# A change to a kernel

A Trainium2 kernel in raw Bass. Each change is traced through the code before it is run; then its result is given, and at the end why.

## The inputs

The reference program's inputs, by name, type and shape:

~~~text
x: float32 [16, 56, 128]
ctx_1024: float32 [16, 1500, 128]
mask_Bx1xSxS2_if1: int32 [16, 1, 56, 1500]
g_xattn: float32 [2]
g_ffn: float32 [2]
L0_xattn_Wv: float32 [8, 8]
L0_xattn_Wk: float32 [8, 8]
L0_xattn_Wq: float32 [8, 8]
L0_xattn_Wo: float32 [128, 128]
L0_xattn_bo: float32 [128]
L0_ffn_gate_w: float32 [128, 8]
L0_ffn_sh_gate: float32 [128, 256]
L0_ffn_sh_up: float32 [128, 256]
L0_ffn_sh_down: float32 [256, 128]
L0_ffn_rt_gate: float32 [8, 128, 256]
L0_ffn_rt_up: float32 [8, 128, 256]
L0_ffn_rt_down: float32 [8, 256, 128]
L1_xattn_Wq: float32 [1024, 128]
L1_xattn_bq: float32 [1024]
L1_xattn_Wkv: float32 [2048, 128]
L1_xattn_bkv: float32 [2048]
L1_xattn_Wo: float32 [128, 1024]
L1_xattn_bo: float32 [128]
L1_ffn_w_gate: float32 [512, 128]
L1_ffn_w_up: float32 [512, 128]
L1_ffn_w_down: float32 [128, 512]
~~~

## The kernel

This version passes the check below. Parts that the changes do not touch are left out, as marked.

~~~python
import concourse.bass as bass
from concourse import mybir
from contextlib import ExitStack
import math
import struct
F32 = mybir.dt.float32
F16 = mybir.dt.float16
BF16 = mybir.dt.bfloat16
I32 = mybir.dt.int32
ALU = mybir.AluOpType
ACT = mybir.ActivationFunctionType
AX = mybir.AxisListType
def wait(engine, semaphore, value):
    if not isinstance(value, int) or value > 0:
        engine.wait_ge(semaphore, value)
def flamingo_kernel(nc, x, ctx_in, mask, g_xattn, g_ffn,
                    wv0, wk0, wq0, wo0, bo0, gate_w, sh_gate, sh_up, sh_down, rt_gate, rt_up, rt_down,
                    wq1, bq1, wkv1, bkv1, wo1, bo1, w_gate, w_up, w_down, out):
    B, S, E = x.shape
    S2 = ctx_in.shape[1]
    H = 16
# ... lines 22 to 25 left out
    ROWS = H * S
    NTOK = B * S
    TT = NTOK // 128
    HALF = NTOK // 2
# ... lines 30 to 41 left out
    NE = gate_w.shape[1]
    INNER0 = sh_gate.shape[1]
    IC = INNER0 // 128
    INNER1 = w_gate.shape[0]
    JC = INNER1 // 128
# ... lines 47 to 51 left out
    W_SCALE = 2.0 ** 8
    ROUND = 1.5 * 2.0 ** 23
    LAST = B // 2 - 1
    EARLY = (B - 2) * S // 128
    ctx = ExitStack()
    with ctx:
# ... lines 58 to 60 left out
        def sem(name):
            if name not in sems:
                sems[name] = ctx.enter_context(nc.semaphore(name))
            return sems[name]
        ident = sb("ident", [128, 128])
# ... lines 66 to 75 left out
        expert_row = sb("expert_row", [NE, NE, 128], F16)
        x_tok = sb("x_tok", [128, TT, E])
        x_norm = sb("x_norm", [128, TT, E])
        x_norm_t = sb("x_norm_t", [128, NTOK])
# ... lines 80 to 82 left out
        block_t = sb("block_t", [128, NTOK])
        gates = sb("gates", [128, 4])
        tanh_g = sb("tanh_g", [128, 4])
# ... lines 86 to 92 left out
        logits = sb("logits", [128, TT, NE])
# ... lines 94 to 96 left out
        one_hot = sb("one_hot", [128, TT, NE])
        one_hot_t = sb("one_hot_t", [NE, NTOK], F16)
# ... lines 99 to 107 left out
        ident_b = sb("ident_b", [128, 128], BF16)
# ... lines 109 to 124 left out
        at = [0]
        def carve(shape, dt=F32):
            size = 1
            for n in shape[1:]:
                size *= n
            words = size if dt in (F32, I32) else (size + 1) // 2
            t = region[0:shape[0], at[0]:at[0] + words]
            at[0] += words
            assert at[0] <= REGION, at[0]
            if dt is not F32:
                t = t.bitcast(dt)
            if len(shape) > 2:
                dims = [f"d{n}" for n in range(len(shape) - 1)]
                t = t.rearrange(f"p ({' '.join(dims)}) -> p {' '.join(dims)}", **dict(zip(dims, shape[1:])))
            return t
# ... lines 140 to 153 left out
        at[0] = split_at
# ... lines 155 to 165 left out
        at[0] = before_p0
# ... lines 167 to 173 left out
        at[0] = 0
# ... lines 175 to 181 left out
        g_split = carve([128, NE + 1, 2, INNER0], F16)
        u_split = carve([128, NE + 1, 2, INNER0], F16)
        scores_dead = at[0]
        d_split = carve([128, NE + 1, 2, IC, 128], F16)
        at[0] = 0
        q1 = carve([128, 2, B, ROWS], F16)
# ... lines 188 to 196 left out
        before_p1 = at[0]
        p1 = [carve([128, 2, KC, 128 * (b - a)], F16) for a, b in GROUPS1]
        u1 = carve([128, 2, ROWS])
        at[0] = before_p1
        a1_w = carve([128, H, 128])
        xs_split = carve([128, 2, NTOK], F16)
        xn_split = carve([128, 2, NTOK], F16)
        x_exp = [carve([128, 2, 512], F16) for _ in range(2)]
# ... lines 205 to 211 stand in the diff
        tern_words = words // 2
        halves1 = [t.bitcast(F16).rearrange("p (n c k) -> p n c k", n=2, c=KC)
                   for t in (u_flat[:, tern_words:tern_words + KC * 128], wg_sb[:].rearrange("p n j h -> p (n j h)"))]
        w_tern, w_tern_t = (t.bitcast(BF16).rearrange("p (n j h) -> p n j h", n=3, j=JC)
                            for t in (g_flat[:, words:words + words // 2], u_flat[:, 0:words // 2]))
        at[0] = 0
        xq = carve([128, TT, E], BF16)
# ... lines 219 to 227 left out
        bank = ctx.enter_context(nc.psum_tensor("bank", [128, 8, 512], F32))
        U_BANK = 7
        T_BANK = 6
        def score_banks1(par, t):
            first = 3 * ((t + par) % 2)
# ... lines 233 to 276 left out
        def wait_apart(engine, name, *waits):
            for semaphore, count in waits:
                wait(engine, semaphore, count)
            engine.sem_inc(sem(f"passed_{name}"), 1)
# ... lines 281 to 288 left out
        def per_use(b, par, n):
            if isinstance(b, int):
                return ((b - par) // 2 + 1) * n
# ... lines 292 to 299 stand in the diff
            return bank[:, T_BANK, 128 * (t % 4):128 * (t % 4 + 1)]
        def late_turned(t):
            return bank[:, 7, 128:256]
        LATE_AT = 3
        assert EARLY == TT - 1
        def in_bank_7(t):
# ... lines 306 to 336 left out
        def sync_keep(sp, b, par, third):
            if third == 0:
                wait_apart(sp, "sp", (sem("pv_done1"), 4 * (b - 1)))
            part = slice(4 * third, 4 * third + 4)
# ... lines 341 to 343 left out
        def sync_turn1(sp, b, par, t):
            grp = 0 if t < GROUPS1[1][0] else 1
            first = GROUPS1[grp][0]
# ... lines 347 to 365 left out
        def _(sp):
# ... lines 367 to 423 left out
            sp.wait_ge(sem("w_tern"), 3)
# ... lines 425 to 450 left out
        def pool_rstd(pool, number, tiles_before, tiles):
            a, z = tiles
            pool.wait_ge(sem("ln_var"), tiles_before + z - a)
            pool.tensor_scalar(rstd[:, a:z], mean_var[:, a:z, 1], EPS, None, ALU.add).then_inc(sem("ln_eps"), 1)
            pool.wait_ge(sem("ln_eps"), number + 1)
            pool.tensor_tensor(rstd[:, a:z], rstd[:, a:z], half_neg[:, a:z], ALU.pow).then_inc(sem("ln_rstd"), 1)
# ... lines 457 to 461 left out
        def _(pool):
# ... lines 463 to 537 left out
            def layer0(b, par, first, last):
# ... lines 539 to 550 left out
                if isinstance(b, int) and b >= B - 2:
                    pool.wait_ge(sem("in_ffn0"), 16 * 5)
                    w = (g_w, u_w)[b - (B - 2)]
                    pool.tensor_scalar(w[:], w[:], W_SCALE, None, ALU.mult).then_inc(sem("gu_scaled"), 1)
# ... lines 555 to 564 stand in the diff
            pool_rstd(pool, 1, TT, (0, TT))
            pool.wait_ge(sem("ln_norm"), 2 * TT)
            low_weights(1)
            low_weights(2)
# ... lines 569 to 585 stand in the diff
                    pool_high1(pool, b, par, t)
            batches(pool, layer1)
            pool_rstd(pool, 4, 3 * TT, (0, EARLY))
            pool_rstd(pool, 5, 3 * TT + EARLY, (EARLY, TT))
        def pe_norm_t(pe, layer):
            pe.wait_ge(sem("ln_norm"), TT * (layer + 1))
            wait(pe, sem("const"), 1)
# ... lines 593 to 595 left out
        def pe_block_turn(pe, ready, tiles, where, name="block_ready"):
            pe.wait_ge(sem(name), ready)
            for t in tiles:
                pe.transpose(where(t), block_t[:, 128 * t:128 * (t + 1)], ident[:]).then_inc(sem("block_turned"), 1)
        def pe_norm_half(pe, tiles):
            pe.wait_ge(sem("ln_norm"), TT * 2 + tiles[-1] + 1)
            for t in tiles:
                pe.transpose(in_bank_7(t), x_norm[:, t, :], ident[:]).then_inc(sem("ln_turned"), 1)
# ... lines 604 to 681 left out
                pe.wait_ge(sem("residual"), 2 * TT + (4 if t == 3 else EARLY))
# ... lines 683 to 700 left out
                pe.wait_ge(sem("residual"), 2 * TT + 4)
# ... lines 702 to 712 left out
        def pe_pv1(pe, b, par, grp, first, end):
            a, z = GROUPS1[grp]
            cols = 128 * (z - a)
# ... lines 716 to 729 left out
        def _(pe):
# ... lines 731 to 738 left out
            for n in range(2 * H):
                h, half = n // 2, n % 2
# ... lines 741 to 818 left out
            pe.wait_ge(sem("residual"), TT)
# ... lines 820 to 822 left out
            pe_norm_t(pe, 1)
# ... lines 824 to 866 stand in the diff
            for k in range(8):
# ... lines 868 to 925 stand in the diff
            def layer1(b, par, first, last):
                for t in range(T1):
                    if t < T1 - 1:
                        pe_scores1(pe, b, par, t + 1)
                    elif not last:
# ... lines 931 to 991 left out
                    pe.wait_ge(sem("residual"), 3 * TT)
# ... lines 993 to 1002 left out
            for t in range(TT):
                if t + 1 < TT:
                    if t + 1 == EARLY:
                        pe.wait_ge(sem("xq_t"), 2)
                    up1(t + 1)
# ... lines 1008 to 1014 stand in the diff
                act.wait_ge(sem("ln_turned"), TT * layer + (4 if n == 0 else TT))
                cols = 512 if n == 0 else NTOK - 512
                act.copy(x_norm_t[:, 512 * n:512 * n + cols], bank[:, n, 0:cols]).then_inc(sem("ln_t"), 1)
        def act_exp0(act, b, par, h, i):
            act.wait_ge(sem("st0"), b * (2 * NP) + (NP * h + i + 1))
            act.activation(p0[:, 2 * i:2 * i + 2, :], ring0("s", h, i)[0:KP, :, 0:HALF_ROWS], ACT.Exp, scale=SCALE0)\
                .then_inc(sem("exp0"), 1)
        def act_u0(act, b, par, h):
# ... lines 1023 to 1026 left out
            act.copy(u_raw[h][:], bank[:, U_BANK, 0:R0]).then_inc(sem("u_raw0"), 1)
# ... lines 1028 to 1041 left out
        def act_high1(act, b, par, t, u):
            grp = 0 if t < GROUPS1[1][0] else 1
            at = t - GROUPS1[grp][0]
# ... lines 1045 to 1063 left out
        def _(act):
# ... lines 1065 to 1069 left out
            act.activation(tanh_g[:], gates[:], ACT.Tanh).then_inc(sem("tanh_g"), 1)
# ... lines 1071 to 1073 left out
            for n in range(2 * H):
                h, half = n // 2, n % 2
# ... lines 1076 to 1078 left out
                if n == 10:
                    act.wait_ge(sem("w0_made"), 3)
                    act.copy(out0_w[:].rearrange("p a e -> p (a e)"), bank[:, 4, :]).then_inc(sem("w0_sb"), 1)
            load_table(ACT.Exp)
            def layer0(b, par, first, last):
                for h in range(2):
                    for i in range(NP):
                        if i == NP - 1 and (h == 1 or not first):
# ... lines 1087 to 1089 left out
                            act_context0(act, b + 1, 1 - par, i // 2, ring0("prep", i // 2))
                        if h == 0 and i == 1 and par == 1 and not (isinstance(b, int) and b < 3):
# ... lines 1092 to 1098 stand in the diff
            act.wait_ge(sem("gu_scaled"), 2)
            act.wait_ge(sem("st0"), B * 2 * NP)
            gu_high(0)
            gu_high(1)
            act_block0(act, B, ring0("spread", 1))
            act.wait_ge(sem("block_done0"), B)
            act.sem_inc(sem("block_ready"), 1)
            gu_high(2)
            act.wait_ge(sem("w1_turned"), 1)
            for n in range(2):
                act.copy(wo1_t[:, 4 * n:4 * n + 4, :].rearrange("p a b -> p (a b)"), bank[:, 3 + n, :]).then_inc(sem("w1_t"), 1)
            def heads_out(dst, two, k, n, name, scale):
                act.activation(dst[:].rearrange("p (k two) e -> p two k e", two=2)[:, two, 4 * k:4 * k + 4, :],
                               bank[:, n, :].rearrange("p (k e) -> p k e", k=4), ACT.Copy, scale=scale).then_inc(sem(name), 1)
            for i, (k, two, n) in enumerate(((0, 0, 7), (0, 1, 2), (1, 0, 0), (1, 1, 1))):
# ... lines 1114 to 1199 stand in the diff
                    if t == 0 and not first:
                        act_inverse1(act, b - 1, 1)
# ... lines 1202 to 1204 left out
                    has_turn = not (first and t == 0)
                    proj = t == T1 - 1 and par == 0 and not first
# ... lines 1207 to 1241 left out
                    act.sem_inc(sem("block_ready"), 1)
# ... lines 1243 to 1245 left out
        def dve_stats(dve, layer, tiles):
            for t in tiles:
                if layer == 0:
                    dve.wait_ge(sem("in_x"), 16)
                else:
                    dve.wait_ge(sem("residual"), TT * (layer - 1) + t + 1)
                dve.bn_stats(stats[:, t, :], x_tok[:, t, :]).then_inc(sem("ln_stats"), 1)
            for t in tiles:
                dve.wait_ge(sem("ln_stats"), TT * layer + t + 1)
                dve.bn_aggr(mean_var[:, t, :], stats[:, t, :]).then_inc(sem("ln_var"), 1)
        def dve_norm(dve, number, tiles):
            dve.wait_ge(sem("ln_rstd"), number + 1)
            for t in tiles:
                dve.tensor_scalar(x_norm[:, t, :], x_tok[:, t, :], mean_var[:, t, 0:1], rstd[:, t:t + 1],
                                  ALU.subtract, ALU.mult).then_inc(sem("ln_norm"), 1)
        def dve_residual(dve, turned, gate, tiles, where):
            dve.wait_ge(sem("block_turned"), turned)
            for t in tiles:
                dve.scalar_tensor_tensor(x_tok[:, t, :], where(t), tanh_g[:, gate:gate + 1], x_tok[:, t, :],
                                         ALU.mult, ALU.add).then_inc(sem("residual"), 1)
        def dve_max0(dve, b, par, t):
# ... lines 1267 to 1269 left out
            dve.tensor_tensor_reduce(out=masked.rearrange("p (a k) -> p a k", a=3),
                                     in0=bank[0:R0, 0:3, 0:4 * KP],
                                     in1=mask_bias[par][:].rearrange("p (a c) k -> p a (c k)", a=3),
                                     scale=-1.0, scalar=3.0e38, op0=ALU.add, op1=ALU.min,
# ... lines 1274 to 1315 left out
        def dve_low1(dve, b, par, t):
# ... lines 1317 to 1320 left out
            half = halves1[(t + par) % 2]
# ... lines 1322 to 1324 left out
        def _(dve):
# ... lines 1326 to 1353 left out
            for n in range(2 * H):
                h, half = n // 2, n % 2
# ... lines 1356 to 1382 left out
                dve_inv0(dve, B - 1, h, ring0("spread", h))
            dve.wait_ge(sem("tanh_g"), 1)
# ... lines 1385 to 1392 stand in the diff
            top_b = top[:].unsqueeze(2).broadcast_to((128, TT, NE))
            id_b = expert_id[:].unsqueeze(1).broadcast_to((128, TT, NE))
            dve.tensor_tensor(is_top[:], logits[:], top_b, ALU.is_equal).then_inc(sem("route"), 1)
            dve.wait_ge(sem("route"), 2)
            dve.tensor_tensor(is_top[:], is_top[:], id_b, ALU.mult).then_inc(sem("route"), 1)
            dve.wait_ge(sem("route"), 3)
            dve.tensor_reduce(first_top[:], is_top[:], AX.X, ALU.min).then_inc(sem("route"), 1)
            dve.wait_ge(sem("route"), 4)
            dve.tensor_tensor(one_hot[:], id_b, first_top[:].unsqueeze(2).broadcast_to((128, TT, NE)),
                              ALU.is_equal).then_inc(sem("one_hot"), 1)
            dve.wait_ge(sem("score_exp"), 1)
            dve.tensor_scalar(score[:], score[:], 1.0, None, ALU.add).then_inc(sem("route"), 1)
            dve.wait_ge(sem("route"), 5)
            dve.reciprocal(score[:], score[:]).then_inc(sem("route"), 1)
            dve.wait_ge(sem("route"), 6)
# ... lines 1408 to 1433 stand in the diff
                    dve.wait_ge(sem("gu_low"), 6)
                if step < 3:
                    dve.tensor_reduce(abs_sum[:, step:step + 1], wg_sb[:, step].rearrange("p a b -> p (a b)"), AX.X, ALU.add,
                                      apply_absolute_value=True).then_inc(sem("w_abs"), 1)
                elif step == 3:
                    dve.wait_ge(sem("w_abs_all"), 1)
                    dve.tensor_scalar(w_mean[:], bank[:, 7, 0:3], 1.0 / (INNER1 * E), 1e-5, ALU.mult, ALU.max)\
                        .then_inc(sem("w_q"), 1)
                    dve.wait_ge(sem("w_q"), 1)
                    dve.reciprocal(w_scale[:], w_mean[:]).then_inc(sem("w_q"), 1)
                    dve.tensor_tensor(down_scale[:], w_mean[:, 2:3], tanh_g[:, 3:4], ALU.mult).then_inc(sem("w_q"), 1)
                    dve.wait_ge(sem("w_q"), 3)
                else:
                    n = (step - 4) // 3
                    w, r = wg_sb[:, n], w_round[:, n]
                    if step % 3 == 1:
                        dve.tensor_scalar(r, w, w_scale[:, n:n + 1], ROUND, ALU.mult, ALU.add).then_inc(sem("w_q"), 1)
                    elif step % 3 == 2:
                        dve.wait_ge(sem("w_q"), 2 * n + 4)
                        dve.tensor_scalar(r, r, -ROUND, 1.0, ALU.add, ALU.min).then_inc(sem("w_q"), 1)
# ... lines 1454 to 1488 stand in the diff
                    dve.memset(half[:, n, :, KP:128], 0.0).then_inc(sem("const_set"), 1)
            dve.memset(lift[:], LIFT).then_inc(sem("const_set"), 1)
            dve.wait_ge(sem("const_set"), 9)
            dve_max1(dve, 0, 0, 0)
            def layer1(b, par, first, last):
                for t in range(T1):
                    nxt = (b, par, t + 1) if t < T1 - 1 else (b + 1, 1 - par, 0)
# ... lines 1496 to 1504 stand in the diff
                    dve_low1(dve, b, par, t)
                    if last and t == 5:
                        dve_stats(dve, 3, range(EARLY))
                    if last and t == T1 - 1:
                        dve_norm(dve, 4, range(EARLY))
            batches(dve, layer1)
            def quantise(call, a, z):
                dve.wait_ge(sem("ln_norm"), 3 * TT + z)
                done = 9 * call
                amax, scale, x = x_amax[:, a:z], x_qscale[:, a:z], x_norm[:, a:z]
                dve.tensor_reduce(amax, x, AX.X, ALU.max, apply_absolute_value=True).then_inc(sem("xq_s"), 1)
                dve.wait_ge(sem("xq_s"), done + 1)
# ... lines 1517 to 1526 left out
                dve.wait_ge(sem("xq_s"), done + 7)
                dve.tensor_scalar(x, x, ROUND, None, ALU.add).then_inc(sem("xq_s"), 1)
                dve.wait_ge(sem("xq_s"), done + 8)
                dve.tensor_scalar(x, x, -ROUND, 127.0, ALU.add, ALU.min).then_inc(sem("xq_s"), 1)
                dve.wait_ge(sem("xq_s"), done + 9)
                dve.tensor_scalar(xq[:, a:z], x, -128.0, None, ALU.max).then_inc(sem("xq"), 1)
            dve_scale1(dve, B - 1, 1, 0)
            quantise(0, 0, EARLY)
            dve_scale1(dve, B - 1, 1, 1)
            def finish(t):
                dve.wait_ge(sem("down1"), t + 1)
                dve.scalar_tensor_tensor(x_tok[:, t, :], bank[:, 6 + t % 2, 0:128], h_deq[:, t:t + 1], x_tok[:, t, :],
# ... lines 1539 to 1545 stand in the diff
                    quantise(1, EARLY, TT)
                dve.wait_ge(sem("up1"), 2 * t + 2)
                dve.wait_ge(sem("silu1"), t + 1)
                a = act1[:, t % 2, :]
                dve.scalar_tensor_tensor(a, bank[:, 2 * (t % 2) + 1, :], x_deq[:, t, 1:2], silu1[:, t % 2, :],
                                         ALU.mult, ALU.mult).then_inc(sem("act1"), 1)
# ... lines 1552 to 1587 left out
~~~

## The check

Each version is built for the chip and then run in the instruction-level simulator with its race detector on. The run must end, and the outputs must be finite and agree with the reference within bounds. A version can fail by a data race, a semaphore race, a deadlock, NaN or inf, wrong values, a read of memory that it has not written, or a refusal by the build. The simulator fills memory that was never written with NaN and refuses most reads of bytes that still belong to an earlier tile.

## Change 1, to the kernel above

~~~diff
--- before.py
+++ after.py
@@ -205,7 +205,10 @@
         hot_mask = [carve([128, 512], F16) for _ in range(2)]
         silu0 = carve([128, 2, 512])
         act0 = carve([128, 2, 512])
-        act_split = [carve([128, 2, 512], F16) for _ in range(3)]
+        act_split = [carve([128, 2, 512], F16) for _ in range(6)]
+        picked = carve([128, E])
+        hot_g = carve([128, TT, NE])
+        shared_g = carve([128, 1])
         g_flat, u_flat = (w[:].rearrange("p e i -> p (e i)") for w in (g_w, u_w))
         words = 3 * JC * 128
         w_round = g_flat[:, 0:words].rearrange("p (n j h) -> p n j h", n=3, j=JC)
@@ -292,8 +295,16 @@
             return (b - par) * (n // 2) + n
         def tern_turned(n):
             return bank[:, 7, :].bitcast(BF16)[:, 512 * (n % 2):512 * (n % 2 + 1)]
-        UNITS0 = 2 * (NE + 1) * IC
         FFN_HALVES = [(0, 512), (512, NTOK)]
+        UNITS0 = [(half, shared, ic) for shared in (True, False) for half in range(2) for ic in range(IC)]
+        THIRDS = (2, 0, 1)
+        PICKS = NE + 1
+        def gate_bank(q):
+            return 1 + 2 * (q % 3)
+        def act_of(shared, half, ic):
+            return act_split[2 * half + ic if shared else 2 * IC + ic]
+        def shared_down():
+            return bank[:, 7, 384:512]
         def in_banks_56(t):
             return bank[:, 5 + t // 4, 128 * (t % 4):128 * (t % 4 + 1)]
         def early_turned(t):
@@ -555,10 +566,11 @@
             batches(pool, layer0)
             divide0(B - 1, 1, 0)
             divide0(B - 1, 1, 1)
-            def low_weights(third):
+            def low_weights(n_third):
+                third = THIRDS[n_third]
                 part = slice(3 * third, 3 * third + 3)
                 for n, (w, split) in enumerate(((g_w, g_split), (u_w, u_split))):
-                    pool.wait_ge(sem("gu_high"), 2 * third + n + 1)
+                    pool.wait_ge(sem("gu_high"), 2 * n_third + n + 1)
                     pool.tensor_tensor(split[:, part, 1, :], w[:, part, :], split[:, part, 0, :], ALU.subtract)\
                         .then_inc(sem("gu_low"), 1)
             low_weights(0)
@@ -569,17 +581,17 @@
             def expert_tokens(r):
                 a, z = FFN_HALVES[r // NE]
                 pool.wait_ge(sem("hot_mask"), r + 1)
-                if r >= 2:
-                    n = (r - 2) + (r - 2) // NE
-                    pool.wait_ge(sem("up0"), 2 * IC * (n + 1))
+                if r - 2 == NE - 1:
+                    pool.wait_ge(sem("up0"), 2 * 3 * IC)
+                elif r >= 2:
+                    pool.wait_ge(sem("x_used"), r - 1 - (1 if r - 2 >= NE else 0))
                 pool.tensor_tensor(x_exp[r % 2][:, :, 0:z - a], xs_split[:, :, a:z],
                                    hot_mask[r % 2][:, 0:z - a].unsqueeze(1).broadcast_to((128, 2, z - a)), ALU.mult)\
                     .then_inc(sem("x_exp"), 1)
             pool.wait_ge(sem("xs_t"), 4)
             for r in range(2 * NE):
-                if r == NE + 6:
-                    pool_rstd(pool, 2, 2 * TT, (0, 4))
                 expert_tokens(r)
+            pool_rstd(pool, 2, 2 * TT, (0, 4))
             pool_rstd(pool, 3, 2 * TT + 4, (4, TT))
             def layer1(b, par, first, last):
                 for t in range(T1):
@@ -824,43 +836,66 @@
             pe.wait_ge(sem("in_ffn0"), 16 * 5)
             pe.wait_ge(sem("ln_t"), 4)
             for t in range(TT):
-                last = pe.matmul(bank[:, 2, NE * t:NE * (t + 1)], x_norm_t[:, 128 * t:128 * (t + 1)],
+                last = pe.matmul(bank[:, 7, NE * t:NE * (t + 1)], x_norm_t[:, 128 * t:128 * (t + 1)],
                                  gate_w_sb[:], start=True, stop=True)
             last.then_inc(sem("logits"), 1)
+            def gate_up(q, e, moving, first, last_e, name):
+                half, shared, ic = UNITS0[q]
+                a, z = FFN_HALVES[half]
+                if first:
+                    wait(pe, sem("act0"), q - 2)
+                for at, w in ((0, g_split), (1, u_split)):
+                    for wl, xl in ((0, 0), (0, 1), (1, 0)):
+                        last = pe.matmul(bank[:, gate_bank(q) + at, 0:z - a], w[:, e, wl, 128 * ic:128 * (ic + 1)], moving[xl],
+                                         start=(first and wl + xl == 0), stop=(last_e and wl == 1))
+                    if last_e:
+                        last.then_inc(sem("up0"), 1)
+                if name is not None:
+                    last.then_inc(sem(name), 1)
+            def shared_unit(q):
+                a, z = FFN_HALVES[UNITS0[q][0]]
+                gate_up(q, NE, [xn_split[:, xl, a:z] for xl in range(2)], True, True, None)
+            def hot_rows(r):
+                half, e = r // NE, r % NE
+                a, z = FFN_HALVES[half]
+                wait(pe, sem("hot_mask"), r)
+                pe.matmul(bank[:, 0, 0:z - a], expert_row[:, e, :], one_hot_t[:, a:z],
+                          start=True, stop=True).then_inc(sem("hot_rows"), 1)
+            def down(t):
+                half = t // 4
+                pe.wait_ge(sem("act_low"), len(UNITS0) - 2 * (1 - half))
+                if t == 0:
+                    pe.wait_ge(sem("d_low"), 3)
+                wait(pe, sem("picked"), PICKS * t)
+                tok = slice(128 * (t % 4), 128 * (t % 4 + 1))
+                for ic in range(IC):
+                    for al, wl in ((0, 0), (0, 1), (1, 0)):
+                        begin, end = ic + al + wl == 0, ic == IC - 1 and al == 1
+                        for k in range(2):
+                            pe.matmul(bank[:, 5 + k, :].rearrange("p (e h) -> p e h", e=4), act_of(False, half, ic)[:, al, tok],
+                                      d_split[:, 4 * k:4 * k + 4, wl, ic, :], start=begin, stop=end)
+                        last = pe.matmul(shared_down(), act_of(True, half, ic)[:, al, tok], d_split[:, NE, wl, ic, :],
+                                         start=begin, stop=end)
+                last.then_inc(sem("down0"), 1)
+            def turn_ternary(pe, n):
+                pe.wait_ge(sem("w_tern"), n + 1)
+                for j in range(JC):
+                    last = pe.transpose(tern_turned(n)[:, 128 * j:128 * (j + 1)], w_tern[:, n, j, :], ident_b[:])
+                last.then_inc(sem("w_turned"), 1)
+            pe.wait_ge(sem("xn_t"), 4)
+            pe.wait_ge(sem("gu_low"), 2)
+            shared_unit(0)
             pe.wait_ge(sem("heads_sb"), 8)
+            shared_unit(1)
             pe.wait_ge(sem("one_hot"), 1)
             for t in range(TT):
-                last = pe.transpose(bank[0:NE, t // 4, 128 * (t % 4):128 * (t % 4 + 1)], one_hot[:, t, :], ident[:])
+                last = pe.transpose(bank[0:NE, 7 * (t // 4), 128 * (t % 4):128 * (t % 4 + 1)], one_hot[:, t, :], ident[:])
             last.then_inc(sem("hot_turned"), 1)
             pe.wait_ge(sem("x_scored"), 1)
             for t in range(TT):
                 last = pe.transpose(in_banks_56(t), x_norm[:, t, :], ident[:])
             last.then_inc(sem("xs_turned"), 1)
-            def hot_rows(n):
-                half, e = n // (NE + 1), n % (NE + 1)
-                if e < NE:
-                    a, z = FFN_HALVES[half]
-                    r = half * NE + e
-                    wait(pe, sem("hot_mask"), r)
-                    pe.matmul(bank[:, 0, 0:z - a], expert_row[:, e, :], one_hot_t[:, a:z],
-                              start=True, stop=True).then_inc(sem("hot_rows"), 1)
-            def down(m):
-                n, ic = m // IC, m % IC
-                half, e = n // (NE + 1), n % (NE + 1)
-                a, z = FFN_HALVES[half]
-                pe.wait_ge(sem("act_low"), m + 1)
-                if m == 0:
-                    pe.wait_ge(sem("d_low"), 3)
-                for wl, al in ((0, 0), (0, 1), (1, 0)):
-                    last = pe.matmul(bank[:, 5 + half, 0:z - a], d_split[:, e, wl, ic, :], act_split[m % 3][:, al, 0:z - a],
-                                     start=(e == 0 and ic == 0 and wl + al == 0), stop=(e == NE and ic == IC - 1 and wl == 1))
-                last.then_inc(sem("down0"), 1)
             pe.wait_ge(sem("hot_t"), 1)
-            def turn_ternary(pe, n):
-                pe.wait_ge(sem("w_tern"), n + 1)
-                for j in range(JC):
-                    last = pe.transpose(tern_turned(n)[:, 128 * j:128 * (j + 1)], w_tern[:, n, j, :], ident_b[:])
-                last.then_inc(sem("w_turned"), 1)
             hot_rows(0)
             for k in range(8):
                 last = pe.matmul(bank[:, 7, 2 * k:2 * k + 2], wk1_sb[:, k, :], bq1_pad[:, k, :], start=True, stop=True)
@@ -868,58 +903,51 @@
                 last = pe.matmul(bank[:, 7, H:H + 1], wo1_t[:, k, :], bv1_col[:, k:k + 1], start=(k == 0), stop=(k == 7))
             last.then_inc(sem("w1_bias"), 1)
             pe.wait_ge(sem("xs_t"), 4)
-            for m in range(UNITS0):
-                n, ic = m // IC, m % IC
-                half, e = n // (NE + 1), n % (NE + 1)
+            shared_unit(2)
+            hot_rows(1)
+            shared_unit(3)
+            for r in range(2 * NE):
+                half, e = r // NE, r % NE
                 a, z = FFN_HALVES[half]
-                if ic == 0:
-                    if n + 1 < 2 * (NE + 1):
-                        hot_rows(n + 1)
-                    if e < NE:
-                        pe.wait_ge(sem("x_exp"), half * NE + e + 1)
-                    if half == 0 and e % 3 == 0:
-                        pe.wait_ge(sem("gu_low"), 2 * (e // 3) + 2)
-                    if n == NE:
-                        pe.wait_ge(sem("xn_t"), 3)
-                wait(pe, sem("act0"), m - 1)
-                for w, at in ((g_split, 0), (u_split, 1)):
-                    for wl, xl in ((0, 0), (0, 1), (1, 0)):
-                        moving = x_exp[(half * NE + e) % 2][:, xl, 0:z - a] if e < NE else xn_split[:, xl, a:z]
-                        last = pe.matmul(bank[:, 1 + 2 * (m % 2) + at, 0:z - a], w[:, e, wl, 128 * ic:128 * (ic + 1)], moving,
-                                         start=(wl + xl == 0), stop=(wl == 1))
-                    last.then_inc(sem("up0"), 1)
-                if m >= 2:
-                    down(m - 2)
-                if m == 5:
+                pe.wait_ge(sem("x_exp"), r + 1)
+                if half == 0 and e in (0, 3):
+                    pe.wait_ge(sem("gu_low"), 2 * (e // 3) + 4)
+                if r + 2 < 2 * NE:
+                    hot_rows(r + 2)
+                moving = [x_exp[r % 2][:, xl, 0:z - a] for xl in range(2)]
+                for ic in range(IC):
+                    gate_up(2 * IC + IC * half + ic, e, moving, e == 0, e == NE - 1,
+                            "x_used" if ic == IC - 1 and e < NE - 1 else None)
+                if r == 2:
                     pe.wait_ge(sem("bias1"), 2)
                     pe.wait_ge(sem("w_abs"), 3)
                     pe.matmul(bank[:, 7, 0:3], ones_f[:], abs_sum[:], start=True, stop=True).then_inc(sem("w_abs_all"), 1)
-                if m == 18:
+                if r == NE - 1:
                     turn_ternary(pe, 0)
                     turn_ternary(pe, 1)
-                if m == 20:
+                if r == NE:
                     pe.wait_ge(sem("w_t"), 2)
                     turn_ternary(pe, 2)
-                if m == UNITS0 // 2 + 5:
+                if r == NE + 1:
                     pe.wait_ge(sem("w_t"), 3)
-                    pe_block_turn(pe, 2, range(4), in_bank_7)
-                if m == UNITS0 // 2 + 15:
-                    pe_norm_half(pe, range(4))
-            down(UNITS0 - 2)
-            down(UNITS0 - 1)
+                if NE + 1 <= r < NE + 5:
+                    down(r - NE - 1)
+            pe_norm_half(pe, range(4))
             for n in range(2 * H):
                 h, half = n % H, n // H
                 if n == 0:
                     pe.wait_ge(sem("ln_t"), 5)
-                    pe.wait_ge(sem("act0"), UNITS0)
-                if n == 4:
-                    pe_block_turn(pe, 3, range(4, TT), in_bank_7)
+                    pe.wait_ge(sem("act0"), len(UNITS0) - 1)
+                if n == 2:
+                    pe.wait_ge(sem("act0"), len(UNITS0))
+                if n in (3, 5, 7):
+                    down(4 + (n - 3) // 2)
                 if n == H:
                     pe_norm_half(pe, range(4, TT))
                     pe.wait_ge(sem("ln_t"), 6)
                 if n >= 4:
                     pe.wait_ge(sem("q1_low"), n - 3)
-                pe.matmul(bank[:, n % 4, 0:HALF], a1_w[:, h, :], x_norm_t[:, HALF * half:HALF * (half + 1)],
+                pe.matmul(bank[:, 1 + n % 4, 0:HALF], a1_w[:, h, :], x_norm_t[:, HALF * half:HALF * (half + 1)],
                           start=True, stop=True).then_inc(sem("q1_made"), 1)
             pe.wait_ge(sem("q1_low"), 2 * H)
             pe_scores1(pe, 0, 0, 0)
@@ -1008,7 +1036,7 @@
                 if t == 0:
                     pe_proj1(pe, B)
                 if t == 1:
-                    pe_block_turn(pe, 4, range(EARLY, TT), late_turned)
+                    pe_block_turn(pe, 2, range(EARLY, TT), late_turned)
                 down1(t)
         def act_norm_t(act, layer):
             for n in range(2):
@@ -1092,7 +1120,8 @@
                             act_block0(act, b - 1, ring0("spread", 0))
             batches(act, layer0)
             act_u0(act, B - 1, 1, 1)
-            def gu_high(third):
+            def gu_high(n_third):
+                third = THIRDS[n_third]
                 part = slice(3 * third, 3 * third + 3)
                 for w, split in ((g_w, g_split), (u_w, u_split)):
                     act.copy(split[:, part, 0, :], w[:, part, :]).then_inc(sem("gu_high"), 1)
@@ -1114,86 +1143,93 @@
                 act.wait_ge(sem("heads_made"), i + 1)
                 heads_out(a1_w, two, k, n, "heads_sb", SCALE1)
             act_norm_t(act, 1)
+            for n, (a, z) in enumerate(FFN_HALVES):
+                act.copy(xn_split[:, 0, a:z], bank[:, n, 0:z - a]).then_inc(sem("xn_t"), 1)
             for i, (k, two, n) in enumerate(((0, 0, 3), (0, 1, 4), (1, 0, 5), (1, 1, 6))):
                 act.wait_ge(sem("heads_made"), i + 5)
                 heads_out(out1_w, two, k, n, "heads_sb", 1.0)
             act.wait_ge(sem("top"), 1)
             act.activation(score[:], top[:], ACT.Exp, scale=-1.0).then_inc(sem("score_exp"), 1)
             load_table(ACT.Silu)
-            act.wait_ge(sem("in_down0"), 32)
-            act.wait_ge(sem("block_ready"), 1)
-            for third in range(3):
+            def silu_out(q):
+                a, z = FFN_HALVES[UNITS0[q][0]]
+                act.wait_ge(sem("up0"), 2 * q + 1)
+                wait(act, sem("act0"), q - 1)
+                act.activation(silu0[:, q % 2, 0:z - a], bank[:, gate_bank(q), 0:z - a], ACT.Silu, scale=1.0 / W_SCALE)\
+                    .then_inc(sem("silu0"), 1)
+            def act_high(q):
+                half, shared, ic = UNITS0[q]
+                a, z = FFN_HALVES[half]
+                act.wait_ge(sem("act0"), q + 1)
+                if half == 1 and not shared:
+                    act.wait_ge(sem("down0"), 4)
+                act.copy(act_of(shared, half, ic)[:, 0, 0:z - a], act0[:, q % 2, 0:z - a]).then_inc(sem("act_high"), 1)
+            def hot_mask_out(r):
+                a, z = FFN_HALVES[r // NE]
+                act.wait_ge(sem("hot_rows"), r + 1)
+                wait(act, sem("x_exp"), r - 1)
+                act.copy(hot_mask[r % 2][:, 0:z - a], bank[:, 0, 0:z - a]).then_inc(sem("hot_mask"), 1)
+            def down_high(third):
                 part = slice(3 * third, 3 * third + 3)
                 act.activation(d_split[:, part, 0].rearrange("p e c h -> p e (c h)"),
                                d_w[:, part].rearrange("p e c h -> p e (c h)"), ACT.Copy, scale=W_SCALE)\
                     .then_inc(sem("d_high"), 1)
+            silu_out(0)
+            silu_out(1)
             act.wait_ge(sem("hot_turned"), 1)
             for n in range(2):
                 cols = 512 if n == 0 else NTOK - 512
-                last = act.copy(one_hot_t[:, 512 * n:512 * n + cols], bank[0:NE, n, 0:cols])
+                last = act.copy(one_hot_t[:, 512 * n:512 * n + cols], bank[0:NE, 7 * n, 0:cols])
             last.then_inc(sem("hot_t"), 1)
             act.wait_ge(sem("xs_turned"), 1)
             for a, z in FFN_HALVES:
                 act.copy(xs_split[:, 0, a:z], bank[:, 5 if a == 0 else 6, 0:z - a]).then_inc(sem("xs_t"), 1)
-            def hot_mask_out(n):
-                half, e = n // (NE + 1), n % (NE + 1)
-                if e < NE:
-                    a, z = FFN_HALVES[half]
-                    r = half * NE + e
-                    act.wait_ge(sem("hot_rows"), r + 1)
-                    wait(act, sem("x_exp"), r - 1)
-                    act.copy(hot_mask[r % 2][:, 0:z - a], bank[:, 0, 0:z - a]).then_inc(sem("hot_mask"), 1)
-            def act_high(m):
-                a, z = FFN_HALVES[m // (UNITS0 // 2)]
-                act.wait_ge(sem("act0"), m + 1)
-                wait(act, sem("down0"), m - 2)
-                act.copy(act_split[m % 3][:, 0, 0:z - a], act0[:, m % 2, 0:z - a]).then_inc(sem("act_high"), 1)
-            def block_out(half):
-                a, z = FFN_HALVES[half]
-                act.wait_ge(sem("down0"), (half + 1) * (UNITS0 // 2))
-                act.activation(block_t[:, a:z], bank[:, 5 + half, 0:z - a], ACT.Copy, scale=1.0 / W_SCALE)\
-                    .then_inc(sem("block_out"), 1)
-                act.wait_ge(sem("block_out"), half + 1)
-                act.sem_inc(sem("block_ready"), 1)
             def norm_half_out(tiles):
                 act.wait_ge(sem("ln_turned"), TT * 2 + tiles[-1] + 1)
-                act.wait_ge(sem("xn_t"), 3)
+                act.wait_ge(sem("xn_t"), 4)
                 act.copy(x_norm_t[:, 128 * tiles[0]:128 * (tiles[-1] + 1)], bank[:, 7, 0:128 * len(tiles)])\
                     .then_inc(sem("ln_t"), 1)
             hot_mask_out(0)
             act.wait_ge(sem("w1_bias"), 1)
             act.activation(q_bias[:], bank[:, 7, 0:H], ACT.Copy, scale=SCALE1).then_inc(sem("bias1"), 1)
             act.activation(bias1[:], bank[:, 7, H:H + 1], ACT.Identity, bias=bo1_col[:]).then_inc(sem("bias1"), 1)
-            act.copy(xn_split[:, 0, :], x_norm_t[:]).then_inc(sem("xn_t"), 1)
-            for m in range(UNITS0):
-                a, z = FFN_HALVES[m // (UNITS0 // 2)]
-                act.wait_ge(sem("up0"), 2 * m + 1)
-                wait(act, sem("act0"), m - 1)
-                act.activation(silu0[:, m % 2, 0:z - a], bank[:, 1 + 2 * (m % 2), 0:z - a], ACT.Silu, scale=1.0 / W_SCALE)\
-                    .then_inc(sem("silu0"), 1)
-                if m % IC == 0 and m // IC + 1 < 2 * (NE + 1):
-                    hot_mask_out(m // IC + 1)
-                if m >= 1:
-                    act_high(m - 1)
-                if m == UNITS0 // 2 + 2:
-                    block_out(0)
-                if m in (19, 21):
-                    for n in ((0, 1), (2,))[(m - 19) // 2]:
+            act_high(0)
+            act_high(1)
+            hot_mask_out(1)
+            for q in (2, 3):
+                silu_out(q)
+            for q in (2, 3):
+                act_high(q)
+            act.wait_ge(sem("in_down0"), 32)
+            act.wait_ge(sem("block_ready"), 1)
+            for r in range(2 * NE):
+                if r == NE:
+                    silu_out(4)
+                    silu_out(5)
+                if r + 2 < 2 * NE:
+                    hot_mask_out(r + 2)
+                if 1 <= r < 4:
+                    down_high(r - 1)
+                if r == NE:
+                    act_high(4)
+                    act_high(5)
+                if r in (NE - 1, NE):
+                    for n in ((0, 1), (2,))[r - NE + 1]:
                         act.wait_ge(sem("w_turned"), n + 1)
                         act.copy(w_tern_t[:, n].rearrange("p a b -> p (a b)"), tern_turned(n)).then_inc(sem("w_t"), 1)
-                if m == UNITS0 // 2 + 16:
-                    norm_half_out(range(4))
-            act_high(UNITS0 - 1)
+            silu_out(6)
+            silu_out(7)
+            norm_half_out(range(4))
+            act_high(6)
+            act_high(7)
             for n in range(2 * H):
                 h, half = n % H, n // H
                 if n == H:
                     norm_half_out(range(4, TT))
                 act.wait_ge(sem("q1_made"), n + 1)
                 act.activation(q1[:, 0, 8 * half:8 * half + 8, S * h:S * (h + 1)],
-                               bank[:, n % 4, 0:HALF].rearrange("p (b s) -> p b s", s=S), ACT.Identity,
+                               bank[:, 1 + n % 4, 0:HALF].rearrange("p (b s) -> p b s", s=S), ACT.Identity,
                                bias=q_bias[:, h:h + 1]).then_inc(sem("q1_high"), 1)
-                if n == 1:
-                    block_out(1)
             load_table(ACT.Exp)
             def layer1(b, par, first, last):
                 for t in range(T1):
@@ -1385,8 +1421,12 @@
             dve_residual(dve, TT, 0, range(TT), in_banks_56)
             dve_stats(dve, 1, range(TT))
             dve_norm(dve, 1, range(TT))
+            dve.wait_ge(sem("xn_t"), 2)
+            for n, (a, z) in enumerate(FFN_HALVES):
+                dve.tensor_tensor(xn_split[:, 1, a:z], bank[:, n, 0:z - a], xn_split[:, 0, a:z], ALU.subtract)\
+                    .then_inc(sem("xn_t"), 1)
             dve.wait_ge(sem("logits"), 1)
-            dve.tensor_copy(logits[:].rearrange("p t e -> p (t e)"), bank[:, 2, 0:TT * NE]).then_inc(sem("route"), 1)
+            dve.tensor_copy(logits[:].rearrange("p t e -> p (t e)"), bank[:, 7, 0:TT * NE]).then_inc(sem("route"), 1)
             dve.wait_ge(sem("route"), 1)
             dve.tensor_reduce(top[:], logits[:], AX.X, ALU.max).then_inc(sem("top"), 1)
             dve.wait_ge(sem("top"), 1)
@@ -1408,26 +1448,65 @@
             dve.wait_ge(sem("ln_turned"), 2 * TT)
             dve.tensor_tensor(x_norm[:], x_norm[:], score[:].unsqueeze(2).broadcast_to((128, TT, E)), ALU.mult)\
                 .then_inc(sem("x_scored"), 1)
-            dve.wait_ge(sem("xs_t"), 2)
-            for a, z in FFN_HALVES:
-                dve.tensor_tensor(xs_split[:, 1, a:z], bank[:, 5 if a == 0 else 6, 0:z - a], xs_split[:, 0, a:z], ALU.subtract)\
-                    .then_inc(sem("xs_t"), 1)
-            for third in range(3):
+            dve.tensor_scalar(hot_g[:].rearrange("p t e -> p (t e)"), one_hot[:].rearrange("p t e -> p (t e)"),
+                              tanh_g[:, 2:3], 1.0 / W_SCALE, ALU.mult, ALU.mult).then_inc(sem("hot_g"), 1)
+            dve.tensor_scalar(shared_g[:], tanh_g[:, 2:3], 1.0 / W_SCALE, None, ALU.mult).then_inc(sem("hot_g"), 1)
+            def act_up(q):
+                a, z = FFN_HALVES[UNITS0[q][0]]
+                dve.wait_ge(sem("silu0"), q + 1)
+                dve.wait_ge(sem("up0"), 2 * q + 2)
+                wait(dve, sem("act_low"), q - 1)
+                dve.scalar_tensor_tensor(act0[:, q % 2, 0:z - a], bank[:, gate_bank(q) + 1, 0:z - a], 1.0 / W_SCALE,
+                                         silu0[:, q % 2, 0:z - a], ALU.mult, ALU.mult).then_inc(sem("act0"), 1)
+            def act_low(q):
+                half, shared, ic = UNITS0[q]
+                a, z = FFN_HALVES[half]
+                split = act_of(shared, half, ic)
+                dve.wait_ge(sem("act_high"), q + 1)
+                dve.tensor_tensor(split[:, 1, 0:z - a], act0[:, q % 2, 0:z - a], split[:, 0, 0:z - a],
+                                  ALU.subtract).then_inc(sem("act_low"), 1)
+            def down_low(third):
                 part = slice(3 * third, 3 * third + 3)
                 dve.wait_ge(sem("d_high"), third + 1)
                 dve.scalar_tensor_tensor(d_split[:, part, 1].rearrange("p e c h -> p e (c h)"),
                                          d_w[:, part].rearrange("p e c h -> p e (c h)"), W_SCALE,
                                          d_split[:, part, 0].rearrange("p e c h -> p e (c h)"), ALU.mult, ALU.subtract)\
                     .then_inc(sem("d_low"), 1)
-            dve.wait_ge(sem("xn_t"), 1)
+            def pick(t):
+                def of(e):
+                    return bank[:, 5 + e // 4, 128 * (e % 4):128 * (e % 4 + 1)]
+                done = PICKS * t
+                dve.wait_ge(sem("down0"), t + 1)
+                dve.wait_ge(sem("residual"), TT + t)
+                if t == 0:
+                    dve.wait_ge(sem("hot_g"), 2)
+                dve.tensor_scalar(picked[:], of(4), hot_g[:, t, 4:5], None, ALU.mult).then_inc(sem("picked"), 1)
+                dve.scalar_tensor_tensor(x_tok[:, t, :], of(0), hot_g[:, t, 0:1], x_tok[:, t, :],
+                                         ALU.mult, ALU.add).then_inc(sem("picked"), 1)
+                for e in range(1, 4):
+                    dve.wait_ge(sem("picked"), done + 2 * e - 1)
+                    dve.scalar_tensor_tensor(picked[:], of(4 + e), hot_g[:, t, 4 + e:5 + e], picked[:],
+                                             ALU.mult, ALU.add).then_inc(sem("picked"), 1)
+                    dve.wait_ge(sem("picked"), done + 2 * e)
+                    dve.scalar_tensor_tensor(x_tok[:, t, :], of(e), hot_g[:, t, e:e + 1], x_tok[:, t, :],
+                                             ALU.mult, ALU.add).then_inc(sem("picked"), 1)
+                dve.wait_ge(sem("picked"), done + 7)
+                dve.scalar_tensor_tensor(picked[:], shared_down(), shared_g[:], picked[:],
+                                         ALU.mult, ALU.add).then_inc(sem("picked"), 1)
+                dve.wait_ge(sem("picked"), done + 9)
+                dve.tensor_tensor(x_tok[:, t, :], x_tok[:, t, :], picked[:], ALU.add).then_inc(sem("residual"), 1)
+            act_up(0)
+            act_up(1)
+            dve.wait_ge(sem("xs_t"), 2)
             for a, z in FFN_HALVES:
-                dve.tensor_tensor(xn_split[:, 1, a:z], x_norm_t[:, a:z], xn_split[:, 0, a:z], ALU.subtract)\
-                    .then_inc(sem("xn_t"), 1)
-            def act_low(m):
-                a, z = FFN_HALVES[m // (UNITS0 // 2)]
-                dve.wait_ge(sem("act_high"), m + 1)
-                dve.tensor_tensor(act_split[m % 3][:, 1, 0:z - a], act0[:, m % 2, 0:z - a], act_split[m % 3][:, 0, 0:z - a],
-                                  ALU.subtract).then_inc(sem("act_low"), 1)
+                dve.tensor_tensor(xs_split[:, 1, a:z], bank[:, 5 if a == 0 else 6, 0:z - a], xs_split[:, 0, a:z], ALU.subtract)\
+                    .then_inc(sem("xs_t"), 1)
+            act_low(0)
+            act_low(1)
+            act_up(2)
+            act_up(3)
+            act_low(2)
+            act_low(3)
             def ternary(step):
                 if step == 0:
                     dve.wait_ge(sem("in_wf"), 48)
@@ -1454,35 +1533,33 @@
                     else:
                         dve.wait_ge(sem("w_q"), 2 * n + 5)
                         dve.tensor_scalar(w_tern[:, n], r, -1.0, None, ALU.max).then_inc(sem("w_tern"), 1)
-            for m in range(UNITS0):
-                a, z = FFN_HALVES[m // (UNITS0 // 2)]
-                if 2 <= m < 5:
-                    ternary(m - 2)
-                if 6 <= m < 16:
-                    ternary(m - 3)
-                dve.wait_ge(sem("silu0"), m + 1)
-                dve.wait_ge(sem("up0"), 2 * m + 2)
-                wait(dve, sem("act_low"), m - 1)
-                dve.scalar_tensor_tensor(act0[:, m % 2, 0:z - a], bank[:, 2 + 2 * (m % 2), 0:z - a], 1.0 / W_SCALE,
-                                         silu0[:, m % 2, 0:z - a], ALU.mult, ALU.mult).then_inc(sem("act0"), 1)
-                if m >= 1:
-                    act_low(m - 1)
-                if m == UNITS0 // 2 + 6:
-                    dve_residual(dve, TT + 4, 2, range(4), in_bank_7)
-                    dve_stats(dve, 2, range(4))
-                if m == UNITS0 // 2 + 12:
-                    dve_norm(dve, 2, range(4))
-            act_low(UNITS0 - 1)
+            for step in range(13):
+                ternary(step)
+                if step in (2, 5, 8):
+                    down_low(step // 3)
+            act_up(4)
+            act_up(5)
+            act_low(4)
+            act_low(5)
+            for t in range(4):
+                pick(t)
+            dve_stats(dve, 2, range(4))
+            dve_norm(dve, 2, range(4))
+            act_up(6)
+            act_up(7)
+            act_low(6)
+            act_low(7)
             for n in range(2 * H):
                 h, half = n % H, n // H
                 dve.wait_ge(sem("q1_high"), n + 1)
                 part = (slice(None), slice(8 * half, 8 * half + 8), slice(S * h, S * (h + 1)))
-                dve.scalar_tensor_tensor(q1[:, 1][part], bank[:, n % 4, 0:HALF].rearrange("p (b s) -> p b s", s=S),
+                dve.scalar_tensor_tensor(q1[:, 1][part], bank[:, 1 + n % 4, 0:HALF].rearrange("p (b s) -> p b s", s=S),
                                          q_bias[:, h:h + 1], q1[:, 0][part], ALU.add, ALU.subtract).then_inc(sem("q1_low"), 1)
-                if n == 4:
-                    dve_residual(dve, 2 * TT, 2, range(4, TT), in_bank_7)
+                if n in (3, 5, 7):
+                    pick(4 + (n - 3) // 2)
+                if n == 7:
                     dve_stats(dve, 2, range(4, TT))
-                if n == 9:
+                if n == 11:
                     dve_norm(dve, 3, range(4, TT))
             for half in halves1:
                 for n in range(2):
@@ -1496,9 +1573,9 @@
                     if t in (2, 5) and not first:
                         dve_scale1(dve, b - 1, 1 - par, 0 if t == 2 else 1)
                     if last and t == 4:
-                        dve_residual(dve, 2 * TT + 4, 1, range(4), early_turned)
+                        dve_residual(dve, TT + 4, 1, range(4), early_turned)
                     if last and t == 5:
-                        dve_residual(dve, 2 * TT + EARLY, 1, range(4, EARLY), early_turned)
+                        dve_residual(dve, TT + EARLY, 1, range(4, EARLY), early_turned)
                     if not (last and t == T1 - 1):
                         dve_max1(dve, *nxt)
                     dve_inv1(dve, b, par, t)
@@ -1539,7 +1616,7 @@
                                          ALU.mult, ALU.add).then_inc(sem("final"), 1)
             for t in range(TT):
                 if t == 2:
-                    dve_residual(dve, 3 * TT, 1, range(EARLY, TT), late_turned)
+                    dve_residual(dve, 2 * TT, 1, range(EARLY, TT), late_turned)
                     dve_stats(dve, 3, range(EARLY, TT))
                 if t == LATE_AT:
                     dve_norm(dve, 5, range(EARLY, TT))
~~~

### Trace

1. The hunks in order.
 - Carves: `act_split` goes from 3 to 6, and `picked`, `hot_g`, `shared_g` are new.
 - Helpers: `UNITS0` becomes a list of 8, with `THIRDS`, `gate_bank`, `act_of`, `shared_down`.
 - Pool: `low_weights` order, the `x_exp` reuse waits (`up0`, `x_used`), and `pool_rstd` 2 moved.
 - PE: logits to bank 7, `gate_up` accumulating over experts, `down` per token tile in banks 5, 6, 7, query matmuls in banks 1 to 4, and block turn 4 becomes 2.
 - ACT: `gu_high` order, `xn_split` taken from PSUM, new silu/high/mask order, `block_out` gone.
 - DVE: `xn_split` low part from PSUM, `pick`, ternary steps in one run, residual counts lowered.

2. Sizes. EARLY The old `UNITS0` and its `m` values fit IC=2, NE=8. The list order is: q0,q1 shared half 0; q2,q3 shared half 1; q4,q5 experts half 0; q6,q7 experts half 1. The call `2 * IC + IC * half + ic` gives 4, 5, 6, 7, matching.

3. Space. Growth is 1536 + 128 + 56 + 1 words, under 7 KiB. `REGION` and the other carves are left out, so no total can be formed and earlier tenants of these bytes cannot be named.

4. Does `up0` keep its meaning? It rises twice per unit, only at `last_e`: shared units give 8, r=7 gives 12, r=15 gives 16. `silu_out(q)` waits 2q+1 and `act_up` 2q+2. No instruction gets two increments, since `x_used` needs `e < NE - 1`. Counts agree.

5. Is `x_exp[r % 2]` overwritten early? r=2 waits `x_used` 1; r=8 waits 7 (expert 6). At r=9 the prior user is expert 7 of half 0, which has no `x_used`, and `up0` 12 covers it. r=10 waits 8, the first of half 1; r=15 waits 13 (e=5). Closed.

6. Gate banks: q0..q7 use pairs 1,3,5,1,3,5,1,3. `wait(pe, sem("act0"), q - 2)` requires unit q-3 to be evacuated: q3 waits 1, q4 waits 2, q7 waits 5. Each open accumulation has its own bank, so a `start` never clears another open group; the Trainium skill's PSUM page says that flag clears a whole bank's bits in its quadrants.

7. First uses of these banks. Banks 0 and 1 are read by ACT and then by DVE after `xn_t` 2; `shared_unit(0)` waits `xn_t` 4. Bank 2 was read by an ACT head copy before those copies. Banks 3 to 6 wait `heads_sb` 8. Unit 2 takes 5 and 6 after `xs_t` 4. One-hot turns into 0 and 7 wait `one_hot`, which DVE makes after copying logits from 7. Closed.

8. Weight thirds. Third 2 holds experts 6, 7 and the shared one; `gu_low` 2 releases it, 4 releases third 0 at e=0, and 6 releases third 1 at e=3. `g_split` and `u_split` lie below `scores_dead`, and ACT waits all scores before the first write, so the new order uses equally dead bytes.

9. Is there a waiting cycle near r=2? PE waits `w_abs` 3; DVE reaches ternary steps 0 to 2 after `act_low(3)`, before `down_low(0)`. ACT gives `d_high` 1 to 3 in r=1..3, needing `hot_rows` up to index 5, which PE issues at r=3. Step 3 needs `w_abs_all` from r=2. No cycle.

10. Near r=7..9: PE turns ternary 0 and 1, ACT copies them at its r=7 after `hot_mask_out(9)`, so hot mask 10 exists for PE's r=8. Unit 7 waits `act0` 5, served by ACT's `silu_out(4)` at the start of its r=8. `down(0)` follows `w_t` 3, `act_low` 6 and `d_low` 3, so banks 5, 6, 7 are evacuated. The chain moves.

11. `pick`: increments are 1 + 1 + 6 + 1 = 9 = `PICKS`, and the final add raises `residual`. Waits are done+1, +2 for e=1, up to +5, +6 for e=3, then +7 and +9; each needed predecessor is counted. `down(t)` waits 9t, covering every PSUM read of the earlier pick. `picked` is reused only after `residual` TT+t. Each operation reads at most one PSUM tensor, which is legal for VectorE.

12. Arithmetic: masked tokens are zero for other experts, so accumulating gate and up over e leaves the selected expert's value. `down` multiplies it by all eight experts; `hot_g` selects one and carries the gate times 1/`W_SCALE`. `shared_g` does the same for the shared part. `begin` fires only for the first product and `stop` for the last, (1,0) at ic=1.

13. Does `q1` overwrite live `d_split`? Words: g and u end at 12032, and d covers 12032..14336, which is fp16 24064..28672. `q1[:, 1]` rows are 896 wide, so that is batches 10 to 15, written only at n>=16. The last `down(6)` is issued at n=7, and DVE at n=16 waits `q1_high` 17, behind ACT's wait for `q1_made` 17 from a later matmul; the Trainium skill's TensorE page says matmuls complete in program order. The half 0 writes touch only words 0..3584 and 7168..10752, whose readers finished before `act0` 7 and 8. `q1[:, 1]` begins at word 7168. Closed.

14. Tail: `act_split[4..5]` is rewritten by q6, q7 after `down0` 4. `pe_norm_half` follows `ln_norm` 18, after pick 3. `down(4)` at n=3 follows `ln_t` 5, so ACT has read bank 7. DVE's picks at n=3, 5, 7 need downs issued before those same query matmuls. `residual` reaches 14, as before. `dve_norm` 3 at n=11 precedes PE's n=16.

15. Counts afterwards: seven fewer block turns lower TT+4, TT+EARLY and 2*TT correctly; two removed `block_ready` increments turn 4 into 2. `x_norm_t` is no longer read for `xn_split`, and `xn_t` 4 still precedes its overwrite.

16. Earlier writes: `xn_split` is now filled before `w1_bias`, and `hot_g` before the expert work. Their neighbour `xs_split` was already written before `w1_bias` was awaited, but the carve lines are left out; this stays the residual doubt.

17. No fault follows from the printed lines. The riskiest access is `q1` over `d_split` with late downs outstanding, closed by `q1_made` and the half order. The forecast is a pass, with hidden aliasing the main risk.

Verdict before the run: it passes the check (chance of passing: 75 in 100).

### Result

The version failed with a data race.

~~~text
PsumBankConflict: PSUM bank conflict (core 0): Activation READ(bank) and the earlier PE WRITE(bank) both use PSUM bank 7, partitions 0-31, and nothing orders them: the earlier instruction is PE instruction #4067 and engine Activation is only synchronized with PE instructions through #4063.
Prior Instruction I-3799 :  PE Matmult out=[dt.bfloat16@bank_set+8064:[[8192, 128], [1, 128]]] in=[dt.bfloat16@ident_b_set:[[128, 128], [1, 128]], dt.bfloat16@g_w_set+3968:[[4608, 128], [1, 128]]] start_tensor_calc=True stop_tensor_calc=True is_transpose=True tile_size=(128, 128) tile_position=(0, 0)  update:S[w_turned]++1
Current Instruction I-6778 : ACT TensorCopy wait:S[w_turned]>=1 out=[dt.bfloat16@u_w_set:[[4608, 128], [1, 512]]] in=[dt.bfloat16@bank_set+7168:[[8192, 128], [1, 512]]]  update:S[w_t]++1
~~~

## Trying a fix

The message sets two accesses of PSUM bank 7 against each other. The ACT copy reads at bf16 offset 7168 = 7 * 1024, which is `tern_turned(0)`, after `w_turned` 1. The prior transpose I-3799, PE #4067, writes at 8064 = 7168 + 512 + 3 * 128, the last block of `tern_turned(1)`. PE issues `turn_ternary(pe, 0)` and `turn_ternary(pe, 1)` back to back, so the first count, which covers PE only through #4063, leaves the second turn free to run. The old ACT loop first waited `up0` 2 * 19 + 1 from a later unit; the change's `if r in (NE - 1, NE):` block follows only `hot_mask_out(r + 2)`, whose rows precede the turns. A repair can hold the first copy until both turns end. Raising its `w_turned` wait does so and keeps both turns together. The third turn already waits `w_t` 2 and is read after count 3.

~~~diff
--- before.py
+++ after.py
@@ -1216,5 +1216,5 @@
                 if r in (NE - 1, NE):
                     for n in ((0, 1), (2,))[r - NE + 1]:
-                        act.wait_ge(sem("w_turned"), n + 1)
+                        act.wait_ge(sem("w_turned"), max(n + 1, 2))
                         act.copy(w_tern_t[:, n].rearrange("p a b -> p (a b)"), tern_turned(n)).then_inc(sem("w_t"), 1)
             silu_out(6)
~~~

Count 2 comes from PE #4067 itself, so both copies follow every write of the pair, and the third turn starts only after `w_t` 2. No cycle appears: `turn_ternary(pe, 1)` needs `w_tern` 2, which DVE reaches once ACT has given `d_high` 3 at r = 3. The patch adds no space and no increment. The main risk is a later fault that this one hid, in the query stage or in the left-out carves and scores code. Chance of passing: 82 in 100.

The patched version passed the check.

The run confirms the diagnosis: the race is gone, and no second fault showed behind it. The patched version was not run on a chip. The patch cures the fault by real order, since both turns end before ACT's first copy out of `tern_turned`. It gives up only the overlap of that copy with `turn_ternary(pe, 1)`, which was the fault itself. No printed line needs the same mending.

## Why change 1 failed

The deciding rule, from the Trainium skill's PSUM page, goes by bank and quadrant, not by bytes: each write by another engine to the bank in the same quadrant must be ordered before or after the read, also where it fills the half that is not read. Here the second turn was ordered neither way. Before the change, ACT's `up0` wait for unit 19 came from matmuls that PE issued after both turns, so it covered them.

By that page, a TensorE write that overlaps a ScalarE read in time in one bank and quadrant raises `PSUM_COLLISION` even at disjoint columns, mostly with wrong data read. On hardware ACT's read would be at risk whenever the two overlap in time; this version was not run there.

The trace in hindsight. Step 10 reached the place: "PE turns ternary 0 and 1, ACT copies them at its r=7 after `hot_mask_out(9)`". It asked only whether the chain moves and whether banks 5, 6 and 7 are evacuated before `down(0)`. That ACT starts after both turns was assumed, not checked. `act.wait_ge(sem("w_turned"), n + 1)` with n = 0, beside `bank[:, 7, :]` in `tern_turned`, showed otherwise.

The rewrite removed `act.wait_ge(sem("up0"), 2 * m + 1)` from ACT's path between the turns and the copies. Step 4 recounted `up0` for the units but did not list what else it had ordered.

Step 17's "No fault follows from the printed lines" is therefore false. Its riskiest access, `q1` over `d_split`, drew no complaint in the patched version.

To carry over. When a rewritten loop drops or moves a semaphore wait, check each later PSUM access that relied on it against accesses by another engine to the same bank and quadrant, not only to the same bytes. Each such pair needs an order, whichever way round.
